# A change to a kernel

A Trainium2 kernel in raw Bass. Each change is traced through the code before it is run; then its result is given, and at the end why.

## The kernel

This version passes the check below. Parts that the changes do not touch are left out, as marked.

~~~python
from contextlib import ExitStack
import concourse.bass as bass
from concourse import mybir
ALU = mybir.AluOpType
ACT = mybir.ActivationFunctionType
AX = mybir.AxisListType
F32 = mybir.dt.float32
F32R = mybir.dt.float32r
P = 128
D = 128
S = 64
NB = P // S
GT = 4
GW = GT * P
LN_EPS = 1e-5
def ds(start, size):
    return bass.ds(start, size)
# ... lines 18 to 45 left out
        self.high, self.low = (space.sb(f"{name}_{part}", shape, F32R) for part in ("high", "low"))
def split_matmul(pe, out, left, right, left_at, right_at):
    parts = ((left.high, right.high), (left.high, right.low), (left.low, right.high))
    for n, (a, b) in enumerate(parts):
        last = pe.matmul(out, left_at(a), right_at(b), start=(n == 0), stop=(n == len(parts) - 1))
    return last
# ... lines 52 to 57 left out
def phase_a(nc, T, X, LG, routing, routed, experts, sorted_x, ctx_cols, ident):
    rank_all, slot_of, cum, ones, zeros, SLOTS, REGION, N_SORTED = routing
    w_first, w_second, y_row_of, expert_of, tile_of = routed
    NT = X.shape[1]
    G = NT // GT
    MAX_TILES = NT * P // SLOTS
    BANKS, AHEAD, KEPT = 8, 3, 4
    with ExitStack() as ctx:
# ... lines 66 to 83 left out
        xn_t = m.sb("xn_t", [P, GW])
# ... lines 85 to 93 left out
        SC = T["L0_ffn_ws1"].shape[1] // P
        ws1, ws2 = m.sb("ws1", [P, SC * P]), m.sb("ws2", [P, SC, D])
        bs1, bs2 = m.sb("bs1", [P, SC]), m.sb("bs2", [P, D])
        h_t = m.sb("h_t", [P, SC, GW])
        E = LG.shape[2]
        above, ties = m.sb("above", [P, GT * E, E]), m.sb("ties", [P, GT * E, E])
        before = m.sb("before", [P, E, E])
# ... lines 101 to 117 left out
        full, wl_copied, order = m.sem("full"), m.sem("wl_copied"), m.sem("order")
# ... lines 119 to 132 left out
        HC = T["L0_ffn_w1"].shape[2] // P
# ... lines 134 to 170 left out
        USES = list(filled())
        NUMBER = {name: n for n, name in enumerate(USES)}
        def bank(*name):
            return ps_w[NUMBER[name] % BANKS]
        def full_at(*name):
            return NUMBER[name] + 1
# ... lines 177 to 184 left out
        def _(sp):
            def load(g):
                sp.dma_start(X[:, ds(GT * g, GT), :], x_dram[:, ds(GT * g, GT), :]).then_inc(loaded[g % AHEAD], 16)
                sp.dma_start(q_rows[g % AHEAD][:], q_dram[:, ds(GT * g, GT), :]).then_inc(loaded[g % AHEAD], 16)
# ... lines 189 to 205 left out
            for g in range(G):
# ... lines 207 to 211 left out
                if g == 5:
                    sp.dma_start(w1_all[:, :, 0:HC * P], T["L0_ffn_w1"].rearrange("e d h -> d e h")).then_inc(experts_loaded, 16)
# ... lines 214 to 220 left out
                if g == 12:
                    sp.dma_start(w1_all[:, :, HC * P + HC:], T["L0_ffn_b2"].partition_broadcast(P)).then_inc(experts_loaded, 16)
# ... lines 223 to 226 left out
            for e in range(E):
                row = sp.value_load(tail_row[0:1, e:e + 1], min_val=e * REGION * SLOTS, max_val=((e + 1) * REGION - 1) * SLOTS)
                sp.dma_start(sorted_x[ds(row, SLOTS), :].rearrange("(p a) d -> p (a d)", p=P), zeros[:]).then_inc(tails_filled, 16)
# ... lines 230 to 234 left out
        def _(pool):
            pool.memset(ident[:], 0.0).then_inc(masks_set, 1)
# ... lines 237 to 274 left out
            def offset_x(g):
                pool.wait_ge(cnorm_ready, GT * (g + 1))
                x_g = X[:, GT * g:GT * (g + 1), :]
                pool.tensor_tensor(x_g, x_g, b_l[:].unsqueeze(1).to_broadcast([P, GT, D]), ALU.add).then_inc(x_offset, 1)
# ... lines 279 to 322 left out
        def _(act):
# ... lines 324 to 330 left out
            def take_c_and_q(g):
# ... lines 332 to 334 left out
                act.copy(c_t[g % 2][:], bank("ct", g)[:]).then_inc(ct_ready, 1)
                if g >= 1:
                    act.wait_ge(full, full_at("s", g - 1))
                act.activation(cw_t[:], bank("ct", g)[:], ACT.Identity, bias=w_q[:, 0:1], scale=w_cq[:, 0:1]).then_inc(ct_ready, 1)
# ... lines 339 to 341 left out
                act.copy(q_t[:], bank("qt", g)[:]).then_inc(ct_ready, 1)
# ... lines 343 to 351 left out
            def take_a(g):
# ... lines 353 to 355 left out
                act.copy(a_t[:], bank("at", g)[:]).then_inc(at_ready, 1)
            def take_c2q(g):
# ... lines 358 to 360 left out
                act.copy(c2q_t[:], bank("c2q", g)[:]).then_inc(c2q_ready, 1)
            def take_hidden(g, js):
                for j in js:
                    if g == 0 and j == 0:
                        act.wait_ge(shared_loaded, 64)
                    if g >= 1 and j == 0:
                        act.wait_ge(full, full_at("down", g - 1, 1))
                    act.wait_ge(full, full_at("up", g, j))
                    act.activation(h_t[:, j, :], bank("up", g, j)[:], ACT.Gelu, bias=bs1[:, j:j + 1]).then_inc(h_ready, 1)
            def take_xn(g):
                if g >= 1:
                    act.wait_ge(full, full_at("up", g - 1, SC - 1))
                act.wait_ge(full, full_at("xt", g))
                act.copy(xn_t[:], bank("xt", g)[:]).then_inc(xt_ready, 1)
            act.wait_ge(w_loaded, 16 * (W_LOADS - 1))
            act.wait_ge(full, full_at("wl", 0))
            act.copy(wl_t[:].rearrange("p a b -> p (a b)"), bank("wl", 0)[:]).then_inc(wl_copied, 1)
# ... lines 378 to 397 left out
        def _(dve):
            state = {"order": 0}
            def step(ins):
                state["order"] += 1
                ins.then_inc(order, 1)
# ... lines 403 to 405 left out
            def statistics(g, mv, var, var_ready):
# ... lines 407 to 412 left out
                dve.tensor_scalar(var[:], mv[:, :, 1], LN_EPS, None, ALU.add).then_inc(var_ready, 1)
# ... lines 414 to 419 left out
            def logits(g):
                dve.wait_ge(full, full_at("gate", g))
                dve.tensor_tensor(LG[:, ds(GT * g, GT), :], bank("gate", g)[:, 0:GT * E].rearrange("p (k e) -> p k e", e=E),
                                  gate_b[:].unsqueeze(1).to_broadcast([P, GT, E]), ALU.add).then_inc(logits_ready, 1)
                dve.wait_ge(logits_ready, g + 1)
            def ranks(g):
# ... lines 426 to 439 left out
                dve.tensor_tensor(cum[g % 2][:], cum[1 - g % 2][:], counts[g % 2][:], ALU.add).then_inc(counts_ready, 1)
                step(dve.tensor_tensor_scan(running[:].rearrange("p e t -> p (e t)"), going_on[:].rearrange("p e t -> p (e t)"),
                                            chosen[:].rearrange("p e t -> p (e t)"), 0.0, ALU.mult, ALU.add))
            def slots(g):
                dve.wait_ge(full, full_at("sums", g))
                dve.tensor_tensor(base[:], bank("sums", g)[:, 0:E], region_start[:], ALU.add).then_inc(base_ready, 1)
                dve.wait_ge(base_ready, g + 1)
                step(dve.tensor_tensor(running[:], running[:], base[:].unsqueeze(2).to_broadcast([P, E, GT]), ALU.add))
                ks = ds(GT * g, GT)
# ... lines 449 to 455 left out
                dve.tensor_copy(slot_of[:, :, ks], slot[:, :, ks]).then_inc(slots_ready, 1)
            def place_tiles():
# ... lines 458 to 461 left out
                dve.tensor_tensor(more[:], totals.unsqueeze(2).to_broadcast([P, E, MAX_TILES]),
                                  limits[:].unsqueeze(1).to_broadcast([P, E, MAX_TILES]), ALU.is_gt).then_inc(totals_read, 1)
# ... lines 464 to 485 left out
            def compare_choices():
                dve.tensor_tensor(diff[:], values[:, 1, :], values[:, 0, :], ALU.subtract).then_inc(diff_ready, 1)
# ... lines 488 to 497 left out
            def shift_scores(g):
# ... lines 499 to 504 left out
                dve.tensor_tensor(scores[:], s_view, row_max[:].unsqueeze(2).to_broadcast([P, GT, S]), ALU.subtract).then_inc(s_shifted, 1)
                dve.scalar_tensor_tensor(s_max[:], bank("s", g)[:, GT * S:GT * S + GT], bias_sum[:, 0:1], row_max[:],
                                         ALU.add, ALU.add).then_inc(smax_ready, 1)
            def shift_batches(g):
# ... lines 509 to 513 left out
                dve.tensor_tensor(b_shift[:].rearrange("p (b c) -> p b c", c=S), m_view,
                                  bm[:].unsqueeze(2).to_broadcast([GT, NB, S]), ALU.subtract).then_inc(b_shifted, 1)
# ... lines 516 to 525 left out
            def batch_weights(g):
# ... lines 527 to 532 left out
                dve.tensor_tensor(b_att[:].rearrange("p (b c) -> p b c", c=S), b_view,
                                  brec[:].unsqueeze(2).to_broadcast([GT, NB, S]), ALU.mult).then_inc(batt_ready, 1)
            def spread_batches(g):
# ... lines 536 to 538 left out
                for b in range(NB):
                    h = slice(b * S, b * S + S)
                    dve.tensor_copy(b_diag[h, :, b], bank("bcol", g)[h, 0:GT]).then_inc(bdiag_ready, 1)
            def add_z(g):
# ... lines 543 to 545 left out
                dve.tensor_tensor(x_g, bank("z", g)[:].rearrange("p (k d) -> p k d", d=D), x_g, ALU.add).then_inc(z_added, 1)
                dve.wait_ge(z_added, g + 1)
            def normalise2(g):
# ... lines 549 to 552 left out
                for k in range(GT):
                    dve.tensor_scalar(xn2[g % KEPT][:, k, :], x_row(g, k), mv2[:, k, 0:1], rstd2[:, k:k + 1],
                                      ALU.subtract, ALU.mult).then_inc(xnorm_ready, 1)
# ... lines 556 to 564 left out
            def add_shared(g, half):
                dve.wait_ge(full, full_at("down", g, half))
                x_g = X[:, ds(GT * g + half * GT // 2, GT // 2), :]
                dve.tensor_tensor(x_g, x_g, bank("down", g, half)[:, 0:GT // 2 * D].rearrange("p (k d) -> p k d", d=D),
                                  ALU.add).then_inc(x_added, 1)
# ... lines 570 to 614 left out
        def _(pe):
            state = {"uses": 0}
            def begin(*name):
                n = NUMBER[name]
                assert n == state["uses"], (name, n, state["uses"])
                state["uses"] += 1
                if n >= BANKS:
                    pe.wait_ge(*read_by(*USES[n - BANKS]))
                return ps_w[n % BANKS]
# ... lines 624 to 646 left out
            def transpose_maxima(g):
                w = begin("mrow", g)
                pe.wait_ge(smax_ready, g + 1)
                pe.transpose(w[0:GT, 0:P], s_max[:], ident[:]).then_inc(full, 1)
            def transpose_weights(g):
# ... lines 652 to 658 left out
                pe.transpose(w[:, 0:GT], b_att[:], ident[0:GT, 0:GT]).then_inc(full, 1)
# ... lines 660 to 700 left out
            def feed_up(g, js):
                for j in js:
                    w = begin("up", g, j)
                    if g == 0 and j == 0:
                        pe.wait_ge(shared_loaded, 64)
                    pe.matmul(w[:], ws1[:, j * P:(j + 1) * P], xn_t[:], start=True, stop=True).then_inc(full, 1)
            def feed_down(g, half):
                w = begin("down", g, half)
                pe.wait_ge(h_ready, SC * (g + 1))
                for n in range(GT // 2):
                    k = half * GT // 2 + n
                    for j in range(SC):
                        last = pe.matmul(w[:, n * D:(n + 1) * D], h_t[:, j, k * P:(k + 1) * P], ws2[:, j, :],
                                         start=(j == 0), stop=(j == SC - 1))
                last.then_inc(full, 1)
# ... lines 716 to 763 left out
def phase_d(nc, T, layer1, experts, expert_of, tile_of, sorted_x, sorted_y, ctx_cols, ctx_raw, ctx_t, ident, SLOTS, N_SORTED):
    w1_all, w2_all = experts
    E = w1_all.shape[1]
    HC = w2_all.shape[1] // E
# ... lines 768 to 770 left out
    RX, RY, RW = 4, 4, 4
    with ExitStack() as ctx:
# ... lines 773 to 778 left out
        h_t = [m.sb(f"h_t{i}", [P, HC, SLOTS]) for i in range(2)]
# ... lines 780 to 783 left out
        stored = [m.sem(f"stored{i}") for i in range(RY)]
        xt_psum, xt_ready, w1_ready = m.sem("xt_psum"), m.sem("xt_ready"), m.sem("w1_ready")
        high_made, x_high = m.sem("high_made"), m.sem("x_high")
        h_psum, h_ready, y_psum, y_ready = m.sem("h_psum"), m.sem("h_ready"), m.sem("y_psum"), m.sem("y_ready")
# ... lines 788 to 805 left out
        def _(sp):
            def tile_number(n):
                return sp.value_load(tile_of[0:1, ds(n, 1)], min_val=0, max_val=x_dram.shape[0] - 1)
            def load(i, c):
# ... lines 810 to 812 left out
                sp.dma_start(x_rows[c % RX][:], x_dram[ds(t, 1)].rearrange("n p k d -> p (n k) d")).then_inc(loaded[c % RX], 16)
# ... lines 814 to 827 left out
        def _(pool):
            def store(i, c):
                n = U * i + c
                pool.wait_ge(y_ready, n + 1)
                pool.dma_start(y_dram[ds(n, 1)].rearrange("n p k d -> p (n k) d"), y_rows[c % RY][:]).then_inc(stored[c % RY], 16)
            tiles(pool, store)
            for q in range(RY):
                pool.wait_ge(stored[q], 16 * len([n for n in range(N_SORTED) if n % RY == q]))
        @block.vector
        def _(dve):
            def copy_w1(i, c):
                n = U * i + c
                if not (isinstance(n, int) and n < RW):
                    dve.wait_ge(y_ready, n - RW + 1)
                e = dve.value_load(expert_of[0:1, ds(n, 1)], min_val=0, max_val=E - 1)
                weights = w1_all[:, ds(e, 1), 0:HC * P].rearrange("p a b -> p (a b)")
                dve.tensor_copy(w1[c % RW].high[:], weights).then_inc(high_made, 1)
                dve.tensor_copy(biases[c % RW][:], w1_all[:, ds(e, 1), HC * P:].rearrange("p a b -> p (a b)"))
                dve.wait_ge(high_made, n + 1)
                dve.tensor_tensor(w1[c % RW].low[:], weights, w1[c % RW].high[:], ALU.subtract).then_inc(w1_ready, 1)
            def low_x(i, c):
                n = U * i + c
                dve.wait_ge(x_high, n + 1)
                dve.tensor_tensor(x_t[c % 2].low[:], ps_x[c % 2][:, 0:SLOTS], x_t[c % 2].high[:], ALU.subtract).then_inc(xt_ready, 1)
            def take_y(i, c):
                n = U * i + c
                dve.wait_ge(y_psum, n + 1)
                if not (isinstance(n, int) and n < RY):
                    dve.wait_ge(stored[c % RY], 16 * (i + c // RY))
                dve.tensor_tensor(y_rows[c % RY][:], ps_y[c % 2][:, 0:SLOTS].rearrange("p (k d) -> p k d", d=D),
                                  biases[c % RW][:, HC:].unsqueeze(1).to_broadcast([P, K, D]), ALU.add).then_inc(y_ready, 1)
            def low_layer1(n):
                dve.wait_ge(layer1_high, n + 1)
                dve.tensor_tensor(layer1[n].low[:], loading[n][:], layer1[n].high[:], ALU.subtract).then_inc(layer1_low, 1)
# ... lines 862 to 883 left out
        def _(act):
            def take_x(i, c):
                n = U * i + c
                act.wait_ge(xt_psum, n + 1)
                if not (isinstance(n, int) and n < 2):
                    act.wait_ge(h_psum, HC * (n - 1))
                act.copy(x_t[c % 2].high[:], ps_x[c % 2][:, 0:SLOTS]).then_inc(x_high, 1)
            def gelu(i, c):
# ... lines 892 to 894 left out
                for j in range(HC):
                    act.wait_ge(h_psum, HC * n + j + 1)
                    act.activation(h_t[c % 2][:, j, :], ps_h[j][:, 0:SLOTS], ACT.Gelu,
                                   bias=biases[c % RW][:, j:j + 1]).then_inc(h_ready, 1)
            act.activation(warm[:], ident[:, 0:1], ACT.Gelu)
            take_x(0, 0)
            for n in range(PEEL - 1):
# ... lines 902 to 905 left out
                if 2 <= n < 2 + len(layer1):
                    act.copy(layer1[n - 2].high[:], loading[n - 2][:]).then_inc(layer1_high, 1)
# ... lines 908 to 916 left out
        def _(pe):
# ... lines 918 to 925 left out
            def up(i, c):
# ... lines 927 to 929 left out
                for j in range(HC):
                    if not (isinstance(n, int) and n == 0):
                        pe.wait_ge(h_ready, HC * (n - 1) + j + 1)
                    split_matmul(pe, ps_h[j][:, 0:SLOTS], w1[c % RW], x_t[c % 2], lambda w: w[:, j * P:(j + 1) * P],
                                 lambda x: x[:]).then_inc(h_psum, 1)
            def down(i, c):
                n = U * i + c
                e = pe.value_load(expert_of[0:1, ds(n, 1)], min_val=0, max_val=E - 1)
                pe.wait_ge(h_ready, HC * (n + 1))
                if not (isinstance(n, int) and n < 2):
                    pe.wait_ge(y_ready, n - 1)
# ... lines 941 to 960 left out
def phase_c(nc, T, X, layer1, w_first, w_second, y_row_of, sorted_y, ctx_cols, ctx_raw, ctx_t, ident, out):
    NT = X.shape[1]
    G = NT // GT
    N_HEADS, DH = T["L1_xattn_wq"].shape[1], T["L1_xattn_wq"].shape[2]
    J = N_HEADS // 2
    H = T["L1_ffn_w1"].shape[1]
    HC = H // P
    Q_SCALE = DH ** -0.5
    BANKS, V_RING = 6, 5
    with ExitStack() as ctx:
        m = Space(nc, ctx, "c")
        wq, wk, wv, f1 = layer1
        wo = m.sb("wo", [P, J, D])
        f2 = m.sb("f2", [P, HC, D])
        fb1, fb2 = m.sb("fb1", [P, HC]), m.sb("fb2", [P, D])
        mask = [m.sb(f"mask{i}", [P, GT, S]) for i in range(2)]
        xn_rows, xn4_rows = m.sb("xn_rows", [P, GT, D]), m.sb("xn4_rows", [P, GT, D])
        xn_t = Split(m, "xn_t", [P, GW])
# ... lines 979 to 989 left out
        h_t = m.sb("h_t", [P, HC, GW])
# ... lines 991 to 997 left out
        full, free = m.sem("full"), [m.sem(f"free{i}") for i in range(BANKS)]
        s_psum, s_taken, s_shifted, s_exp, probs_ready = (m.sem(n) for n in ("s_psum", "s_taken", "s_shifted", "s_exp", "probs_ready"))
        x_var, x_rstd, x_normed = m.sem("x_var"), m.sem("x_rstd"), m.sem("x_normed")
        var4_ready, rstd4_ready, xn4_ready = m.sem("var4_ready"), m.sem("rstd4_ready"), m.sem("xn4_ready")
        high_ready, order, pool_order = m.sem("high_ready"), m.sem("order"), m.sem("pool_order")
        gathered_0, added_0 = [m.sem(f"gathered_0_{k}") for k in range(GT)], m.sem("added_0")
        gathered, added = [m.sem(f"gathered{i}") for i in range(2)], m.sem("added")
        biased, y_ready = m.sem("biased"), m.sem("y_ready")
        stored = [m.sem(f"stored{i}") for i in range(2)]
        x_out = rows(out)
        mask_dram = T["mask_Bx1xSxS2_ff0"].rearrange("b o f t -> (b o f) t").rearrange("(n p) t -> p n t", p=P)
        def filled():
# ... lines 1010 to 1027 left out
            yield ("xn", 1)
# ... lines 1029 to 1033 left out
            yield from (("pv", 2, b) for b in range(NB))
            yield from (("q", 1, j) for j in (6, 7))
            yield ("o", 2)
            yield from (("v", GT + 3, h) for h in range(2))
            yield ("xn", 2)
# ... lines 1039 to 1052 stand in the diff
                yield ("q", g + 1, 7)
                yield ("k", g + 1, 0)
            if k == 2 and coming:
# ... lines 1056 to 1062 stand in the diff
                yield from (("k", g + 1, j) for j in (1, 2))
            if k == 2:
                yield from (("up", g - 1, j) for j in (0, 1, 2))
            if k == 3:
                yield ("down", g - 1, 1)
            yield from (("pv", p - 1, b) for b in range(NB))
            if k == 0 and coming:
                yield from (("q", g + 1, j) for j in (4, 5))
            if k == 1:
# ... lines 1072 to 1092 stand in the diff
            return ps_w[NUMBER[name] % BANKS]
        def full_at(*name):
            return NUMBER[name] + 1
        def free_of(*name):
# ... lines 1097 to 1103 stand in the diff
            def load_ctx(g):
                sp.dma_start(ctx_raw[:], ctx_cols[g]).then_inc(ctx_loaded, 16)
            def load_mask(g):
                sp.dma_start(mask[g % 2][:], mask_dram[:, ds(GT * g, GT), :]).then_inc(mask_loaded[g % 2], 16)
# ... lines 1108 to 1115 left out
            sp.dma_start(f2[:], T["L1_ffn_w2"].rearrange("(j p) d -> p j d", p=P)).then_inc(w_loaded, 16)
            with nc.allow_non_contiguous_dma("512 biases, one per partition"):
                sp.dma_start(fb1[:], T["L1_ffn_b1"].rearrange("(j p) -> p j", p=P)).then_inc(w_loaded, 16)
            sp.dma_start(fb2[:], T["L1_ffn_b2"].partition_broadcast(P)).then_inc(w_loaded, 16)
            for g in range(G):
                if g + 2 < G:
                    sp.wait_ge(ctx_low, g + 1)
                    load_ctx(g + 2)
                if 1 <= g and g + 1 < G:
                    sp.wait_ge(s_taken, GT * g)
                    load_mask(g + 1)
# ... lines 1127 to 1137 stand in the diff
            def step(ins):
                state["order"] += 1
                ins.then_inc(pool_order, 1)
                pool.wait_ge(pool_order, state["order"])
            def gather_first(ks):
                for k in ks:
# ... lines 1144 to 1147 left out
            def gather(g, ks):
# ... lines 1149 to 1152 left out
                for k in ks:
# ... lines 1154 to 1157 left out
            def add_experts(g):
                pool.wait_ge(gathered[g % 2], 16 * 2 * GT * ((g + 1) // 2))
                x_g = X[:, ds(GT * g, GT), :]
                for choice, w in enumerate((w_first, w_second)):
                    b = (back_1 if g == 1 else back)[:, choice, :, :]
                    step(pool.tensor_tensor(b, b, w[:, ds(GT * g, GT)].unsqueeze(2).to_broadcast([P, GT, D]), ALU.mult))
                    ins = pool.tensor_tensor(x_g, x_g, b, ALU.add)
                    if choice == 0:
                        step(ins)
                ins.then_inc(added, 1)
            def root_first(half):
                ks = slice(half * GT // 2, (half + 1) * GT // 2)
                pool.wait_ge(x_var, half + 1)
                pool.tensor_tensor(rstd[:, ks], var[:, ks], minus_half[:, ks], ALU.pow).then_inc(x_rstd, 1)
# ... lines 1172 to 1174 left out
            def root4(p):
                pool.wait_ge(var4_ready, p + 1)
                pool.tensor_tensor(rstd4[:], var4[:], minus_half[:, 0:1], ALU.pow).then_inc(rstd4_ready, 1)
            def add_bias(g):
# ... lines 1179 to 1184 stand in the diff
            def scores_made(p):
                pool.wait_ge(s_psum, p + 1)
            gather_first((0, 1, 2))
            pool.wait_ge(half_set, 1)
# ... lines 1189 to 1213 left out
            for p in range(GT, NT):
# ... lines 1215 to 1226 left out
                if k == 2:
                    add_bias(g - 1)
                if k == 2 and g + 2 < G:
                    root_x(g + 2)
                if k == 3 and g + 3 < G:
# ... lines 1232 to 1239 stand in the diff
            def begin(*name):
                n = NUMBER[name]
                assert n == state["uses"], (name, n, state["uses"])
                state["uses"] += 1
                if n >= BANKS:
                    pe.wait_ge(free[n % BANKS], n // BANKS)
                return ps_w[n % BANKS]
            def emptied(*name):
                pe.wait_ge(free_of(*name), free_at(*name))
            def transposes(w, source):
                for k in range(GT):
                    last = pe.transpose(w[:, k * P:(k + 1) * P], source[:, k, :], ident[:])
                last.then_inc(full, 1)
            def first_transposes(name, half):
                ks = range(half * GT // 2, (half + 1) * GT // 2)
                pe.wait_ge(x_normed, ks[-1] + 1)
                w = begin(name, 0)
                for n, k in enumerate(ks):
                    last = pe.transpose(w[:, n * P:(n + 1) * P], xn_rows[:, k, :], ident[:])
                last.then_inc(full, 1)
            def xn_transposes(g):
                pe.wait_ge(x_normed, GT * (g + 1))
                transposes(begin("xn", g), xn_rows)
# ... lines 1263 to 1268 stand in the diff
                for n in range(J // 2):
                    w = begin(name, 0, n)
                    for a in range(2):
                        j = 2 * n + a
                        last = split_matmul(pe, w[:, a * HW:(a + 1) * HW], wq, xn_t, lambda c: c[:, j * P:(j + 1) * P],
                                            lambda x: x[:, half * HW:(half + 1) * HW])
                    last.then_inc(full, 1)
            def project_q(g, js):
                for j in js:
                    if j == 0:
                        emptied("xn", g)
                    w = begin("q", g, j)
                    split_matmul(pe, w[:], wq, xn_t, lambda a: a[:, j * P:(j + 1) * P], lambda x: x[:]).then_inc(full, 1)
            def project_k(g, js):
                for j in js:
                    if j == 0 and g > 0:
                        pe.wait_ge(ctx_low, g)
                    w = begin("k", g, j)
                    split_matmul(pe, w[:], wk, ctx_t, lambda a: a[:, j * P:(j + 1) * P], lambda x: x[:, :, 0:NB, :]).then_inc(full, 1)
            def project_v(p, hs):
                for h in hs:
                    if p >= GT:
                        pe.wait_ge(ctx_low, p // GT)
                    w = begin("v", p, h)
                    split_matmul(pe, w[:], ctx_t, wv, lambda x: x[:, p % GT, h:h + NB, :].rearrange("p b t -> p (b t)"),
                                 lambda a: a[:, h * J * DH:(h + 1) * J * DH]).then_inc(full, 1)
# ... lines 1295 to 1342 left out
            def feed_up(g, js):
                for j in js:
                    if j == 0:
                        emptied("x4", g)
                    w = begin("up", g, j)
                    split_matmul(pe, w[:], f1, xn_t, lambda a: a[:, j * P:(j + 1) * P], lambda x: x[:]).then_inc(full, 1)
            def feed_down(g, half):
                w = begin("down", g, half)
                for n in range(GT // 2):
                    k = half * GT // 2 + n
                    for j in range(HC):
                        if k == 0:
                            emptied("up", g, j)
                        last = pe.matmul(w[:, n * D:(n + 1) * D], h_t[:, j, k * P:(k + 1) * P], f2[:, j, :],
                                         start=(j == 0), stop=(j == HC - 1))
                last.then_inc(full, 1)
# ... lines 1359 to 1374 left out
            project_v(GT, range(2))
# ... lines 1376 to 1379 left out
            project_v(GT + 1, range(2))
            values(1)
            xn_transposes(1)
            project_v(GT + 2, range(2))
# ... lines 1384 to 1388 left out
            values(2)
            project_q(1, (6, 7))
            out_projection(2)
            project_v(GT + 3, range(2))
# ... lines 1393 to 1399 stand in the diff
                if k == 1 and coming:
                    project_q(g + 1, (7,))
                    project_k(g + 1, (0,))
                if k == 2 and coming:
# ... lines 1404 to 1410 stand in the diff
                    project_k(g + 1, (1, 2))
                if k == 2:
                    feed_up(g - 1, (0, 1, 2))
                if k == 3:
                    feed_down(g - 1, 1)
                values(p - 1)
                if k == 0 and coming:
                    project_q(g + 1, (4, 5))
                if k == 1:
# ... lines 1420 to 1448 stand in the diff
                act.wait_ge(full, full_at("v", GT * g - 1, 1))
                act.wait_ge(ctx_loaded, 16 * g)
                high_context(act, ctx_t, ctx_raw).then_inc(ctx_high, 1)
            def high_first(name, half):
                act.wait_ge(full, full_at(name, 0))
                act.copy(xn_t.high[:, half * GW // 2:(half + 1) * GW // 2], bank(name, 0)[:, 0:GW // 2]).then_inc(high_ready, 1)
            def high_xn(g):
                if g >= 3:
                    act.wait_ge(full, full_at("up", g - 3, HC - 1))
# ... lines 1458 to 1461 left out
                act.wait_ge(full, full_at("xn", g))
                act.copy(xn_t.high[:], bank("xn", g)[:]).then_inc(high_ready, 1)
            def high_x4(g):
                if g + 2 < G:
                    act.wait_ge(full, full_at("q", g + 2, J - 1))
                act.wait_ge(full, full_at("x4", g))
                act.copy(xn_t.high[:], bank("x4", g)[:]).then_inc(high_ready, 1)
            def take_first(name, half):
                HW = GW // 2
                for n in range(J // 2):
# ... lines 1472 to 1477 stand in the diff
                        act.wait_ge(s_psum, GT * (g - 1))
                    act.wait_ge(full, full_at("q", g, j))
                    act.mul(q_t[g % 2][:, j, :], bank("q", g, j)[:], Q_SCALE).then_inc(free_of("q", g, j), 1)
            def take_k(g, js):
                for j in js:
# ... lines 1483 to 1485 left out
                    act.copy(k_t[g % 2][:, j, :], bank("k", g, j)[:]).then_inc(free_of("k", g, j), 1)
            def take_v(p, hs):
                for h in hs:
                    if p >= V_RING and h == 0:
                        act.wait_ge(full, full_at("pv", p - V_RING, 1))
                    act.wait_ge(full, full_at("v", p, h))
                    act.copy(v_s[p % V_RING][:, h, :], bank("v", p, h)[:]).then_inc(free_of("v", p, h), 1)
            def take_probs(p):
                if p > 0:
                    act.wait_ge(full, full_at("pv", p - 1, 1))
                for half in range(2):
                    act.wait_ge(full, full_at("pt", p, half))
                    act.copy(p_t[half][:], bank("pt", p, half)[:]).then_inc(free_of("pt", p, half), 1)
            def take_values(p):
                if p > 0:
                    act.wait_ge(full, full_at("o", p - 1))
                for b in range(NB):
                    act.wait_ge(full, full_at("pv", p, b))
                    act.copy(o_t[:, :, b * S:(b + 1) * S],
                             bank("pv", p, b)[:].rearrange("p (j c) -> p j c", c=S)).then_inc(free_of("pv", p, b), 1)
# ... lines 1506 to 1508 left out
            def take_hidden(g, js):
                for j in js:
                    if g > 0 and j == 0:
                        act.wait_ge(full, full_at("down", g - 1, 1))
                    if g == 0 and j == 0:
                        act.wait_ge(added, 1)
                    act.wait_ge(full, full_at("up", g, j))
                    act.activation(h_t[:, j, :], bank("up", g, j)[:], ACT.Relu, bias=fb1[:, j:j + 1]).then_inc(free_of("up", g, j), 1)
# ... lines 1517 to 1533 left out
            take_v(GT, range(2))
            take_probs(1)
            take_v(GT + 1, range(2))
# ... lines 1537 to 1539 left out
            take_v(GT + 2, range(2))
# ... lines 1541 to 1544 left out
            take_values(2)
            exponentials(3)
            take_q(1, (6, 7))
            take_v(GT + 3, range(2))
            high_xn(2)
# ... lines 1550 to 1556 stand in the diff
                    take_q(g + 1, (7,))
# ... lines 1558 to 1564 stand in the diff
                    take_k(g + 1, (1,))
                if k == 2:
                    take_hidden(g - 1, (0,))
                exponentials(p)
                if k == 0 and coming:
                    take_q(g + 1, (3,))
                if k == 1 and coming:
                    take_k(g + 1, (2,))
                if k == 2:
                    take_hidden(g - 1, (1, 2))
                take_values(p - 1)
                if k == 0 and coming:
                    take_q(g + 1, (4, 5))
                if k == 1:
# ... lines 1579 to 1605 stand in the diff
            def step(ins):
                state["order"] += 1
                ins.then_inc(order, 1)
                dve.wait_ge(order, state["order"])
            def row_of(p):
                return X[:, ds(p, 1), :].rearrange("p a b -> p (a b)")
            def low_part(*name):
                dve.wait_ge(high_ready, HIGHS[name] + 1)
                dve.tensor_tensor(xn_t.low[:], bank(*name)[:], xn_t.high[:], ALU.subtract).then_inc(free_of(*name), 1)
            def low_first(name, half):
                dve.wait_ge(high_ready, HIGHS[name, 0] + 1)
                cols = slice(half * GW // 2, (half + 1) * GW // 2)
                dve.tensor_tensor(xn_t.low[:, cols], bank(name, 0)[:, 0:GW // 2], xn_t.high[:, cols], ALU.subtract).then_inc(free_of(name, 0), 1)
# ... lines 1619 to 1625 left out
            def statistics_of(ks, t):
# ... lines 1627 to 1631 left out
                step(dve.bn_aggr(mv[:, ks[-1], :], stats[:, ks[-1], :]))
                return dve.tensor_scalar(var[:, ks[0]:ks[-1] + 1], mv[:, ks[0]:ks[-1] + 1, 1], LN_EPS, None, ALU.add)
            def normalise_rows(ks, t):
                for k in ks:
                    dve.tensor_scalar(xn_rows[:, k, :], row_of(t + k), mv[:, k, 0:1], rstd[:, k:k + 1],
                                      ALU.subtract, ALU.mult).then_inc(x_normed, 1)
# ... lines 1638 to 1645 left out
            def normalise_x(g):
                if g == 1:
                    dve.wait_ge(full, full_at("xnb", 0))
                else:
# ... lines 1650 to 1655 stand in the diff
                ins = dve.tensor_tensor(x_p, x_p, bank("o", p)[:, 0:D], ALU.add)
                ins.then_inc(free_of("o", p), 1)
                dve.wait_ge(free_of("o", p), free_at("o", p))
                step(dve.bn_stats(stats4[:], x_p))
                step(dve.bn_aggr(mv4[:], stats4[:]))
                dve.tensor_scalar(var4[:], mv4[:, 1:2], LN_EPS, None, ALU.add).then_inc(var4_ready, 1)
            def normalise_x4(p):
                if p >= GT and p % GT == 0:
                    dve.wait_ge(full, full_at("x4", p // GT - 1))
                dve.wait_ge(rstd4_ready, p + 1)
                dve.tensor_scalar(xn4_rows[:, p % GT, :], row_of(p), mv4[:, 0:1], rstd4[:, 0:1],
                                  ALU.subtract, ALU.mult).then_inc(xn4_ready, 1)
            def shift(p):
# ... lines 1669 to 1672 left out
                msk = mask[g % 2][:, k, :].unsqueeze(1).to_broadcast([P, 2 * J, S])
                flat = shifted[:].rearrange("p h (j t) -> p (h j) t", t=S)
                dve.tensor_tensor(flat, ps_s[:].rearrange("p h (j t) -> p (h j) t", t=S), msk, ALU.add).then_inc(s_taken, 1)
                dve.wait_ge(s_taken, p + 1)
                step(dve.tensor_reduce(r_max[:], flat, AX.X, ALU.max))
                dve.tensor_tensor(flat, flat, r_max[:].unsqueeze(2).to_broadcast([P, 2 * J, S]), ALU.subtract).then_inc(s_shifted, 1)
            def normalise_probs(p):
                dve.wait_ge(s_exp, p + 1)
                e3 = shifted[:].rearrange("p h (j t) -> p (h j) t", t=S)
                step(dve.tensor_reduce(r_sum[:], e3, AX.X, ALU.add))
# ... lines 1683 to 1685 left out
                for half in range(2):
                    js = slice(half * (J // 2), (half + 1) * (J // 2))
                    dve.tensor_tensor(probs[p % 2][:, js, :, :].rearrange("p j h t -> p h j t"),
                                      shifted[:].rearrange("p h (j t) -> p h j t", t=S)[:, :, js, :],
                                      r_rec[:].rearrange("p (h j) -> p h j", h=2)[:, :, js].unsqueeze(3).to_broadcast([P, 2, J // 2, S]),
                                      ALU.mult).then_inc(probs_ready, 1)
# ... lines 1692 to 1698 stand in the diff
                dve.wait_ge(y_ready, 2 * g + half + 1)
                dve.sem_inc(free_of("down", g, half), 1)
            add_first(0)
            add_first(1)
            statistics_first(0)
            normalise_first(0)
            low_first("xna", 0)
# ... lines 1706 to 1712 left out
            low_first("xnb", 1)
# ... lines 1714 to 1729 left out
            low_part("xn", 2)
            add_attention(2)
            low_ctx(2)
            for p in range(GT, NT):
# ... lines 1734 to 1738 left out
                if k == 3:
                    for half in range(2):
                        finish(g - 1, half)
                normalise_probs(p)
                if k == 1:
                    low_part("x4", g - 1)
                if k == 2 and g + 2 < G:
                    statistics(g + 2)
# ... lines 1747 to 1759 stand in the diff
    HC = T["L0_ffn_w1"].shape[2] // P
    SLOTS = 2 * P
    N_SORTED = (2 * NT * P + E * (SLOTS - 1)) // SLOTS
    REGION = NT * P // SLOTS + 1
    SORTED_ROWS = (E * REGION + N_SORTED - 2 * NT * P // SLOTS) * SLOTS
    sorted_x = nc.dram_tensor("sorted_x", [SORTED_ROWS, D], F32, kind="Internal").ap()
    ctx_cols = nc.dram_tensor("ctx_cols", [NT // GT, P, GW], F32, kind="Internal").ap()
    sorted_y = nc.dram_tensor("sorted_y", [N_SORTED * SLOTS, D], F32, kind="Internal").ap()
    with ExitStack() as ctx:
        m = Space(nc, ctx, "k")
        X, ident = m.sb("X", [P, NT, D]), m.sb("ident", [P, P])
        w_first, w_second = m.sb("w_first", [P, NT]), m.sb("w_second", [P, NT])
        J, FH = T["L1_xattn_wq"].shape[1] // 2, T["L1_ffn_w1"].shape[1]
        layer1 = [Split(m, name, [P, width]) for name, width in (("wq", J * P), ("wk", J * P), ("wv", J * P), ("f1", FH))]
        y_row_of = m.sb("y_row_of", [P, 2, NT], mybir.dt.uint32)
        ctx_raw, ctx_t = m.sb("ctx_raw", [P, GW]), Split(m, "ctx_t", [P, GT, NB + 1, S])
# ... lines 1776 to 1807 left out
~~~

## The check

Each version is built for the chip and then run in the instruction-level simulator with its race detector on. The run must end, and the outputs must be finite and agree with the reference within bounds. A version can fail by a data race, a semaphore race, a deadlock, NaN or inf, wrong values, a read of memory that it has not written, or a refusal by the build. The simulator fills memory that was never written with NaN and refuses most reads of bytes that still belong to an earlier tile.

## Change 1, to the kernel above

~~~diff
--- before.py
+++ after.py
@@ -1039,14 +1039,16 @@
             for p in range(GT, NT):
                 yield from filled_in_slot(p)
             yield from (("pt", NT - 1, half) for half in range(2))
+            yield from (("upa", G - 1, n) for n in range(HC // 2))
             yield from (("pv", NT - 1, b) for b in range(NB))
+            yield ("down", G - 1, 0)
             yield ("o", NT - 1)
-            yield ("x4", G - 1)
-            yield from (("up", G - 1, j) for j in range(HC))
-            yield from (("down", G - 1, half) for half in range(2))
+            yield ("x4b", G - 1)
+            yield from (("upb", G - 1, n) for n in range(HC // 2))
+            yield ("down", G - 1, 1)
         def filled_in_slot(p):
             g, k = divmod(p, GT)
-            coming = g + 1 < G
+            coming, early, last = g + 1 < G, g + 2 < G, g + 1 == G
             if k == 0 and coming:
                 yield from (("q", g + 1, j) for j in (0, 1))
             if k == 1 and coming:
@@ -1056,7 +1058,11 @@
                 yield from (("k", g + 1, j) for j in (5, 6))
             if k == 3:
                 yield ("down", g - 1, 0)
+            if last:
+                yield ("v", p, 0)
             yield from (("pt", p - 1, half) for half in range(2))
+            if last:
+                yield ("v", p, 1)
             if k == 0 and coming:
                 yield from (("q", g + 1, j) for j in (2, 3))
             if k == 1 and coming:
@@ -1072,21 +1078,26 @@
                 yield ("x4", g - 1)
             if k == 1 and coming:
                 yield from (("k", g + 1, j) for j in (3, 4))
+            if k == 1 and early:
                 yield ("v", p + GT, 0)
             if k == 2:
                 yield ("up", g - 1, 3)
             if k == 2 and coming:
                 yield ("k", g + 1, 7)
+            if k == 2 and early:
                 yield ("v", p + GT, 0)
             if k == 3 and g + 2 < G:
                 yield ("xn", g + 2)
-            if k == 3 and coming:
+            if k == 3 and early:
                 yield from (("v", p + GT, h) for h in range(2))
+            if k == 3 and last:
+                yield ("x4a", g)
             yield ("o", p - 1)
             if k == 0 and coming:
                 yield ("q", g + 1, 6)
+            if k == 0 and early:
                 yield from (("v", p + GT, h) for h in range(2))
-            if k in (1, 2) and coming:
+            if k in (1, 2) and early:
                 yield ("v", p + GT, 1)
         NUMBER = {name: n for n, name in enumerate(filled())}
         def bank(*name):
@@ -1097,7 +1108,7 @@
             return free[NUMBER[name] % BANKS]
         def free_at(*name):
             return NUMBER[name] // BANKS + 1
-        HIGHS = {name: n for n, name in enumerate(n for n in NUMBER if n[0] in ("xna", "xnb", "xn", "x4"))}
+        HIGHS = {name: n for n, name in enumerate(n for n in NUMBER if n[0] in ("xna", "xnb", "xn", "x4", "x4a", "x4b"))}
         block = ctx.enter_context(nc.Block())
         @block.sync
         def _(sp):
@@ -1127,11 +1138,14 @@
                 if g >= 2:
                     sp.wait_ge(y_ready, 2 * (g - 1))
                     sp.dma_start(x_out[:, ds(GT * (g - 2), GT), :], X[:, ds(GT * (g - 2), GT), :]).then_inc(stored[g % 2], 16)
-            for g in (G, G + 1):
-                sp.wait_ge(y_ready, 2 * (g - 1))
-                sp.dma_start(x_out[:, ds(GT * (g - 2), GT), :], X[:, ds(GT * (g - 2), GT), :]).then_inc(stored[g % 2], 16)
-            for par in range(2):
-                sp.wait_ge(stored[par], 16 * G // 2)
+            sp.wait_ge(y_ready, 2 * (G - 1))
+            sp.dma_start(x_out[:, ds(GT * (G - 2), GT), :], X[:, ds(GT * (G - 2), GT), :]).then_inc(stored[G % 2], 16)
+            for half in range(2):
+                sp.wait_ge(y_ready, 2 * (G - 1) + half + 1)
+                ks = ds(GT * (G - 1) + half * GT // 2, GT // 2)
+                sp.dma_start(x_out[:, ks, :], X[:, ks, :]).then_inc(stored[(G + 1) % 2], 16)
+            sp.wait_ge(stored[G % 2], 16 * G // 2)
+            sp.wait_ge(stored[(G + 1) % 2], 16 * (G // 2 + 1))
         @block.gpsimd
         def _(pool):
             state = {"order": 0}
@@ -1179,6 +1193,10 @@
                 pool.wait_ge(xn4_ready, GT * (g + 1))
                 x_g = X[:, ds(GT * g, GT), :]
                 pool.tensor_tensor(x_g, x_g, fb2[:].unsqueeze(1).to_broadcast([P, GT, D]), ALU.add).then_inc(biased, 1)
+            def add_last_bias(half):
+                pool.wait_ge(xn4_ready, GT * (G - 1) + (half + 1) * GT // 2)
+                x_h = X[:, ds(GT * (G - 1) + half * GT // 2, GT // 2), :]
+                pool.tensor_tensor(x_h, x_h, fb2[:].unsqueeze(1).to_broadcast([P, GT // 2, D]), ALU.add).then_inc(biased, 1)
             pool.memset(minus_half[:], -0.5).then_inc(half_set, 1)
             def values_made(p):
                 pool.wait_ge(full, full_at("pv", p, NB - 1))
@@ -1232,8 +1250,9 @@
                     scores_made(p)
                     gather(g + 3, (1,))
                 root4(p - 1)
+            add_last_bias(0)
             root4(NT - 1)
-            add_bias(G - 1)
+            add_last_bias(1)
         @block.tensor
         def _(pe):
             state = {"uses": 0}
@@ -1263,6 +1282,32 @@
             def x4_transposes(g):
                 pe.wait_ge(xn4_ready, GT * (g + 1))
                 transposes(begin("x4", g), xn4_rows)
+            def last_transposes(name, half):
+                pe.wait_ge(xn4_ready, GT * (G - 1) + (half + 1) * GT // 2)
+                w = begin(name, G - 1)
+                for n in range(GT // 2):
+                    last = pe.transpose(w[:, n * P:(n + 1) * P], xn4_rows[:, half * GT // 2 + n, :], ident[:])
+                last.then_inc(full, 1)
+            def last_up(name, half):
+                emptied(("x4a", "x4b")[half], G - 1)
+                HW = GW // 2
+                for n in range(HC // 2):
+                    w = begin(name, G - 1, n)
+                    for a in range(2):
+                        j = 2 * n + a
+                        last = split_matmul(pe, w[:, a * HW:(a + 1) * HW], f1, xn_t, lambda c: c[:, j * P:(j + 1) * P],
+                                            lambda x: x[:, half * HW:(half + 1) * HW])
+                    last.then_inc(full, 1)
+            def last_down(half):
+                for n in range(HC // 2):
+                    emptied(("upa", "upb")[half], G - 1, n)
+                w = begin("down", G - 1, half)
+                for n in range(GT // 2):
+                    k = half * GT // 2 + n
+                    for j in range(HC):
+                        last = pe.matmul(w[:, n * D:(n + 1) * D], h_t[:, j, k * P:(k + 1) * P], f2[:, j, :],
+                                         start=(j == 0), stop=(j == HC - 1))
+                last.then_inc(full, 1)
             def project_first(name, half):
                 emptied(("xna", "xnb")[half], 0)
                 HW = GW // 2
@@ -1393,7 +1438,7 @@
             xn_transposes(2)
             for p in range(GT, NT):
                 g, k = divmod(p, GT)
-                coming = g + 1 < G
+                coming, early, last = g + 1 < G, g + 2 < G, g + 1 == G
                 scores(p)
                 if k == 0 and coming:
                     project_q(g + 1, (0, 1))
@@ -1404,7 +1449,11 @@
                     project_k(g + 1, (5, 6))
                 if k == 3:
                     feed_down(g - 1, 0)
+                if last:
+                    project_v(p, (0,))
                 transpose_probs(p - 1)
+                if last:
+                    project_v(p, (1,))
                 if k == 0 and coming:
                     project_q(g + 1, (2, 3))
                 if k == 1 and coming:
@@ -1420,29 +1469,35 @@
                     x4_transposes(g - 1)
                 if k == 1 and coming:
                     project_k(g + 1, (3, 4))
+                if k == 1 and early:
                     project_v(p + GT, (0,))
                 if k == 2:
                     feed_up(g - 1, (3,))
                 if k == 2 and coming:
                     project_k(g + 1, (7,))
+                if k == 2 and early:
                     project_v(p + GT, (0,))
                 if k == 3 and g + 2 < G:
                     xn_transposes(g + 2)
-                if k == 3 and coming:
+                if k == 3 and early:
                     project_v(p + GT, range(2))
+                if k == 3 and last:
+                    last_transposes("x4a", 0)
                 out_projection(p - 1)
                 if k == 0 and coming:
                     project_q(g + 1, (6,))
+                if k == 0 and early:
                     project_v(p + GT, range(2))
-                if k in (1, 2) and coming:
+                if k in (1, 2) and early:
                     project_v(p + GT, (1,))
             transpose_probs(NT - 1)
+            last_up("upa", 0)
             values(NT - 1)
+            last_down(0)
             out_projection(NT - 1)
-            x4_transposes(G - 1)
-            feed_up(G - 1, range(HC))
-            for half in range(2):
-                feed_down(G - 1, half)
+            last_transposes("x4b", 1)
+            last_up("upb", 1)
+            last_down(1)
         @block.scalar
         def _(act):
             def high_ctx(g):
@@ -1472,6 +1527,19 @@
                     act.wait_ge(full, full_at(name, 0, n))
                     act.mul(q_t[0][:, 2 * n:2 * n + 2, half * HW:(half + 1) * HW],
                             bank(name, 0, n)[:].rearrange("p (a c) -> p a c", a=2), Q_SCALE).then_inc(free_of(name, 0, n), 1)
+            def high_last(name, half):
+                act.wait_ge(full, full_at("up", G - 2, HC - 1))
+                act.wait_ge(full, full_at(name, G - 1))
+                act.copy(xn_t.high[:, half * GW // 2:(half + 1) * GW // 2], bank(name, G - 1)[:, 0:GW // 2]).then_inc(high_ready, 1)
+            def take_last_hidden(name, half):
+                act.wait_ge(full, full_at("down", G - 2, 1))
+                HW = GW // 2
+                for j in range(HC):
+                    act.wait_ge(full, full_at(name, G - 1, j // 2))
+                    ins = act.activation(h_t[:, j, half * HW:(half + 1) * HW], bank(name, G - 1, j // 2)[:, (j % 2) * HW:(j % 2 + 1) * HW],
+                                         ACT.Relu, bias=fb1[:, j:j + 1])
+                    if j % 2 == 1:
+                        ins.then_inc(free_of(name, G - 1, j // 2), 1)
             def take_q(g, js):
                 for j in js:
                     if g >= 2 and j == 0:
@@ -1550,7 +1618,7 @@
             high_ctx(2)
             for p in range(GT, NT):
                 g, k = divmod(p, GT)
-                coming = g + 1 < G
+                coming, early, last = g + 1 < G, g + 2 < G, g + 1 == G
                 if k == 0 and coming:
                     take_q(g + 1, (0, 1))
                 if k == 1 and coming:
@@ -1558,7 +1626,11 @@
                     take_k(g + 1, (0,))
                 if k == 2 and coming:
                     take_k(g + 1, (5, 6))
+                if last:
+                    take_v(p, (0,))
                 take_probs(p - 1)
+                if last:
+                    take_v(p, (1,))
                 if k == 0 and coming:
                     take_q(g + 1, (2,))
                 if k == 1 and coming:
@@ -1579,27 +1651,33 @@
                     high_x4(g - 1)
                 if k == 1 and coming:
                     take_k(g + 1, (3, 4))
+                if k == 1 and early:
                     take_v(p + GT, (0,))
                 if k == 2:
                     take_hidden(g - 1, (3,))
                 if k == 2 and coming:
                     take_k(g + 1, (7,))
+                if k == 2 and early:
                     take_v(p + GT, (0,))
                 if k == 3 and g + 2 < G:
                     high_xn(g + 2)
-                if k == 3 and coming:
+                if k == 3 and early:
                     take_v(p + GT, range(2))
                 if k == 3 and g + 2 < G:
                     high_ctx(g + 2)
+                if k == 3 and last:
+                    high_last("x4a", 0)
                 if k == 0 and coming:
                     take_q(g + 1, (6,))
+                if k == 0 and early:
                     take_v(p + GT, range(2))
-                if k in (1, 2) and coming:
+                if k in (1, 2) and early:
                     take_v(p + GT, (1,))
             take_probs(NT - 1)
+            take_last_hidden("upa", 0)
             take_values(NT - 1)
-            high_x4(G - 1)
-            take_hidden(G - 1, range(HC))
+            high_last("x4b", 1)
+            take_last_hidden("upb", 1)
         @block.vector
         def _(dve):
             state = {"order": 0}
@@ -1650,6 +1728,11 @@
                     dve.wait_ge(full, full_at("xn", g - 1))
                 dve.wait_ge(x_rstd, g + 2)
                 normalise_rows(range(GT), GT * g)
+            def low_last(name, half):
+                dve.wait_ge(high_ready, HIGHS[name, G - 1] + 1)
+                cols = slice(half * GW // 2, (half + 1) * GW // 2)
+                dve.tensor_tensor(xn_t.low[:, cols], bank(name, G - 1)[:, 0:GW // 2], xn_t.high[:, cols],
+                                  ALU.subtract).then_inc(free_of(name, G - 1), 1)
             def add_attention(p):
                 dve.wait_ge(full, full_at("o", p))
                 x_p = row_of(p)
@@ -1692,7 +1775,7 @@
                 dve.wait_ge(probs_ready, 2 * (p + 1))
             def finish(g, half):
                 dve.wait_ge(full, full_at("down", g, half))
-                dve.wait_ge(biased, g + 1)
+                dve.wait_ge(biased, G + half if g == G - 1 else g + 1)
                 x_g = X[:, ds(GT * g + half * GT // 2, GT // 2), :]
                 ins = dve.tensor_tensor(x_g, x_g, bank("down", g, half)[:, 0:GT // 2 * D].rearrange("p (k d) -> p k d", d=D), ALU.add)
                 ins.then_inc(y_ready, 1)
@@ -1747,13 +1830,15 @@
                 if k == 3 and g + 2 < G:
                     low_part("xn", g + 2)
                     low_ctx(g + 2)
+                if k == 3 and g + 1 == G:
+                    low_last("x4a", 0)
                 add_attention(p - 1)
             normalise_x4(NT - 2)
+            finish(G - 1, 0)
             add_attention(NT - 1)
             normalise_x4(NT - 1)
-            low_part("x4", G - 1)
-            for half in range(2):
-                finish(G - 1, half)
+            low_last("x4b", 1)
+            finish(G - 1, 1)
 def build(nc, T, out):
     NT = T["x"].shape[0] * T["x"].shape[1] // P
     E = T["L0_ffn_gate_w"].shape[1]
~~~

### Trace

1. Diff inventory.
- `filled()` tail: the last group's x4, up and down uses become x4a, upa, down 0 and x4b, upb, down 1. This alters PSUM numbering (`BANKS` = 6).
- `filled_in_slot`: v of the last group moves from slot p-GT to slot p, and x4a is added at k == 3.
- `HIGHS`: two new names.
- SP: the final store is split in halves, with new `stored` totals.
- Pool: `add_last_bias` by half, on X and `biased`.
- PE: `last_transposes`, `last_up`, `last_down`, and the v moves.
- ACT: `high_last`, `take_last_hidden`, and the v moves.
- DVE: `low_last`, a new `biased` threshold, and `finish(G - 1, 0)` placed before `add_attention(NT - 1)`.

2. Does PE use banks in the numbered order? For the last slot (p = NT-1, k = 3) the generator gives, relative: down0 0, v0 1, pt 2 and 3, v1 4, down1 5, pv 6 and 7, x4a 8, o 9. The tail gives pt 10 and 11, upa 12 and 13, pv 14 and 15, D0 16, o 17, x4b 18, upb 19 and 20, D1 21. PE calls `feed_down(g-1,0)`, `project_v(p,(0,))`, `transpose_probs`, `project_v(p,(1,))`, `feed_down(g-1,1)`, `values`, `last_transposes("x4a",0)`, `out_projection`, then the tail in the same order. In an early group at k = 0, both sides give q6 and then v. At k = 1 or 2 both give v0 before o and v1 after. The assert in `begin` holds. HC is 4 (512 biases), so upa has two uses.

3. Can a bank wait close a cycle? Each use n needs n-6 freed.
- Index 6 (pv0) needs down0, freed by DVE `finish(g-1, 0)`. In the DVE slot that comes before `normalise_probs(p)` and needs only the down uses, indices 0 and 5.
- Index 5 needs the previous slot's o, freed by the `add_attention` that closed that slot.
- Index 4 needs up3, taken by ACT in the k = 2 slot.
- Index 12 needs pv0, from `take_values(p-1)`, earlier on ACT than `take_last_hidden`.
- Index 14 needs x4a, freed by `low_last`; index 15 needs o(NT-2), freed by `add_attention(NT-2)`.
- Index 16 needs pt 10, 18 and 19 need upa, 20 and 21 need pv 14 and 15. All of these are taken before ACT reaches `high_last("x4b",1)`.

4. Can x4a itself stall? It waits `xn4_ready` >= NT-2, meaning rows through NT-3 are normalised. The slot's normalisation lines are left out. After the loop comes `normalise_x4(NT - 2)`, so NT-3 is issued within the loop, and the printed end of the slot is `low_last` followed directly by `add_attention(p-1)`. Its place is therefore before `low_last`. Its rstd comes from `root4(p-1)` in the preceding Pool slot. No cycle arises.

5. Does `finish(G-1, 0)` block DVE for ever? It needs full of D0 and `biased` >= G. D0 needs upa emptied by ACT and pv(NT-1), which needs probs already made by `normalise_probs(NT-1)`. It does not need o(NT-1). Pool issues `add_last_bias(0)` before `root4(NT-1)`, waiting only NT-2. So DVE proceeds to `add_attention(NT-1)`, and `root4(NT-1)` follows.

6. `biased` values: `add_bias(g-1)` for g = 1..G-1 gives G-1 increments, and the two halves give G and G+1. The threshold `G + half` matches. `finish(G-2)` waits G-1, also right. Pool is the sole incrementer of these.

7. `xn_t` is overwritten by x4a. Could the G-2 up matmuls still read it? `act.wait_ge(full, full_at("up", G - 2, HC - 1))` covers all columns of high. The low write waits `HIGHS[name, G-1] + 1`, which follows that ACT copy and so inherits the wait. ACT's `high_ready` increments run x4(G-2), x4a, x4b, in `HIGHS` order. The x4b writes take columns 256..511, while upa reads only 0..255. PE reads after `emptied("x4a")`, which implies both low and high are done.

8. `h_t`: the first half is written after full of down(G-2,1), index 5, and the second half waits the same. D0 reads columns 0..255 (k = 0, 1), disjoint from the upb writes. ACT increments free only at odd j. The skill page on PSUM calls ScalarE's queue strict FIFO, and the odd activation's completion increment comes after the even one in that queue. `last_down` waits both upa banks, hence all four j.

9. PSUM groups in one upa bank: columns 0:256 run all three split products, then 256:512 starts. As the skill page on PSUM states, the second start clears bits over the bank but not data, and the first group is already finished, so nothing is lost. ACT reads only after the single `full` increment at the bank's end, so there is no collision with PE. For x4a the two readers are ordered: DVE waits ACT's `high_ready`.

10. Moved v: does `ctx_t` still hold group G-1 at slot NT-4..NT-1? The last `high_ctx` is g+2 = G-1, issued in group G-3 at k = 3. It waits v(GT*(G-1)-1, 1), a tile of group G-2, which group G-3 (early true) still projects. Nothing rewrites `ctx_t` afterwards. `project_v` waits `ctx_low` >= G-1. No v is lost: group G-2 slots make none, and the four last slots each make v(p, 0) and v(p, 1).

11. Is `v_s` written before `values(p)`? The wait lines in `values` are left out. In ACT order, `take_v(p,(1,))` precedes `take_probs(p)`, whose copies feed `values(p)`. For NT-1, `take_probs(NT-1)` comes after the loop. The ring slot waits pv(p-5, 1), long issued. Is ACT's wait for v(p, 0) at slot start circular? PE needs only scores(p), down0 and an older free. At slot NT-4 v0 needs a use six back, in the previous slot, whose takers on ACT and DVE precede this slot. It closes.

12. `xn4_rows`: NT-2 and NT-1 write slots 2 and 3 while x4a reads 0 and 1. Slots 2 and 3 were freed when `normalise_x4(NT-4)` waited full x4(G-2), a use that still exists. The name ("x4", G-1) is gone; the printed calls reach only g-1 <= G-2.

13. X: `add_last_bias(0)` touches rows NT-4 and NT-3 after their normalisation; DVE adds after `biased`; SP reads after `y_ready` 2(G-1)+1. Row NT-1 work is disjoint. `x_h` and the `fb2` broadcast both have shape [P, 2, D], SBUF only, so they are legal on Pool.

14. `stored`: with G even, as the old equal totals needed, parity G%2 gets G/2 DMAs. The other gets G/2-1 plus two halves, that is G/2+1. Only full totals are waited on, so sharing between two DMAs does no harm. `last` in the PE body shadows nothing, since the helpers assign their own.

15. Weighing: no fault was found. The riskiest new access is the x4a overwrite of `xn_t`, closed by the wait on `full_at("up", G - 2, HC - 1)`. The remaining doubt lies in left-out lines of `values` and the DVE slot. The version is expected to pass.

Verdict before the run: it passes the check (chance of passing: 88 in 100).

### Result

The version passed the check. It also gave the right result on a Trainium2 chip.

## Why change 1 passed

A near version deadlocked:

~~~text
DeadlockException: Deadlock detected!
simulate(): machine quiescent with 14 timeline(s) still parked — deadlock:
  Core 0: PE waits for DVE, DVE waits for PE.
  The program has branches, so an instruction said to be still to come may never run.
  Core 0: PE is stuck at I-9863 (EventSemaphore, just before kernel.py:50): c_ctx_low (Sem179) is 2 and must be >= 3. DVE I-21256 (TensorTensor, kernel.py:763) would add 1, but comes 1073 instructions after I-19451, where DVE is stuck.
  Core 0: DVE is stuck at I-19451 (TensorTensor, kernel.py:1758): c_s
~~~

From that version to this one:

~~~diff
--- before.py
+++ after.py
@@ -1830,7 +1830,7 @@
                 if k == 3 and g + 2 < G:
                     low_part("xn", g + 2)
+                    low_ctx(g + 2)
                 if k == 3 and g + 1 == G:
                     low_last("x4a", 0)
-                    low_ctx(g + 2)
                 add_attention(p - 1)
             normalise_x4(NT - 2)
~~~

The easiest break is the hand-over of the context's low halves. The loop waits on `ctx_low` at `project_k` and in `project_v`, where `pe.wait_ge(ctx_low, p // GT)` is the wait. The supply is DVE's `low_ctx(g + 2)` under `if k == 3 and g + 2 < G:`, which runs in every group that has a group two ahead. The new guard for `low_last("x4a", 0)` stands directly below it and must not take it over.

The near version moved the call under `if k == 3 and g + 1 == G:`. It then runs only in the last group's last slot. `ctx_low` stayed at 2. PE needed 3, likely at g = 2, k = 0, where `project_v(p + GT, range(2))` with p = 8 gives 12 // GT = 3. The message says the DVE instruction that would add 1 comes 1073 instructions after the one where DVE is stuck. DVE waits for PE on a semaphore whose name is cut at `c_s`, likely `s_psum` in `shift`, since PE's later scores never came.

The deciding rule, that an increment placed in queue order behind a wait which depends on it never runs, comes from the code and the message. Here the call stays under its own guard, and both simulator and chip gave the right result.

The trace in hindsight. The forecast was right. Steps 2, 3, 5, 7 and 9 carried it, and their use numbers recount correctly. Step 10 came nearest to the near version's fault: it cited "`project_v` waits `ctx_low` >= G-1" but never named the DVE call that raises it. Step 3 is false where it says `finish` "needs only the down uses": it also has `dve.wait_ge(biased, G + half if g == G - 1 else g + 1)`; step 6 shows that this count is met. Step 11 says of v(p, 0) that PE "needs only scores(p), down0 and an older free", but `project_v` also waits `ctx_low` >= p // GT, which step 10 does name. Step 4 (place of the normalisation), step 11 (waits in `values`) and step 14 (G even) rested partly on left-out lines or on shapes that are not printed. The simulator pass settles the open deadlock doubts of steps 4 and 11 for the simulated program; the chip run gave the right result.

To carry over. When guarded blocks are added to a pipelined loop beside calls that raise a semaphore, check for every awaited value in which trip its increment is issued and that the issuing queue can reach it before anything that depends on that wait.
